# A change to a kernel

A Trainium2 kernel in Tile. Each change is traced through the code before it is run; then its result is given, and at the end why.

## The kernel

This version passes the check below. Parts that the changes do not touch are left out, as marked.

~~~python
from contextlib import ExitStack
import numpy as np
import concourse.bass as bass
import concourse.tile as tile
from concourse import mybir
from concourse._compat import with_exitstack
F32 = mybir.dt.float32
I32 = mybir.dt.int32
AF = mybir.ActivationFunctionType
ALU = mybir.AluOpType
AX = mybir.AxisListType
PSUM = bass.MemoryType.PSUM
DRAM = bass.MemoryType.DRAM
PE = mybir.EngineType.PE
P = 128
W = 256
HEADS = 4
DH = 32
NREL = 23
# ... lines 20 to 26 stand in the diff
    ident = np.eye(P, dtype=np.float32)
    gavg = np.zeros((P, P), np.float32)
    for g in range(P // 4):
        gavg[4 * g : 4 * g + 4, 4 * g : 4 * g + 4] = 0.25
    kb = np.zeros((HEADS, 32, 6, 10), np.float32)
    for c in range(10):
        kb[:, c, :, c] = 1.0
    for r in range(6):
        kb[:, 10 + r, r, :] = 1.0
    kb[:, 16, :, 6:] = NEG
    kb[:, 17, :, :4] = NEG
# ... lines 38 to 48 stand in the diff
    return {
        "c_ident": ident,
        "c_sel": sel.reshape(P, P),
# ... lines 52 to 58 stand in the diff
        self.nc, self.glob, self.small, self.gavg, self.ns = nc, glob, small, gavg, ns
    def new(self, name, tag):
        return self.glob.tile([P, self.ns * 4, 6], F32, tag=tag, name=name)
    def chunk(self, st, n, t):
        for c in range(t.shape[1] // 2):
            self.nc.vector.bn_stats(
                st[:, n + c, :], t[:, 2 * c : 2 * c + 2, :].rearrange("p a w -> p (a w)")
            )
    def group(self, st, ps_pool, name):
        nc, glob, small, gavg = self.nc, self.glob, self.small, self.gavg
        mv = small.tile([P, 2], F32, tag="mv", name=f"mv_{name}")
        nc.vector.bn_aggr(mv, st.rearrange("p n k -> p (n k)"))
        pm = ps_pool.tile([P, 512], F32, tag="pj", name=f"pm_{name}")
        nc.tensor.matmul(pm[:, 0:1], gavg, mv[:, 0:1], start=True, stop=True)
        mean = glob.tile([P, 1], F32, tag=f"mean_{name}", name=f"mean_{name}")
        nc.vector.tensor_copy(mean, pm[:, 0:1])
        d = small.tile([P, 1], F32, tag="d", name=f"d_{name}")
        nc.vector.tensor_sub(d, mv[:, 0:1], mean)
        q = small.tile([P, 1], F32, tag="q", name=f"q_{name}")
        nc.vector.tensor_mul(q, d, d)
        nc.vector.tensor_add(q, q, mv[:, 1:2])
        pv = ps_pool.tile([P, 512], F32, tag="pj", name=f"pv_{name}")
        nc.tensor.matmul(pv[:, 0:1], gavg, q, start=True, stop=True)
        v = small.tile([P, 1], F32, tag="v", name=f"v_{name}")
        nc.vector.tensor_scalar(v, pv[:, 0:1], 1e-5, None, ALU.add)
        sd = small.tile([P, 1], F32, tag="sd", name=f"sd_{name}")
        nc.scalar.activation(sd, v, AF.Sqrt)
        r0 = small.tile([P, 1], F32, tag="r0", name=f"r0_{name}")
        nc.vector.reciprocal(r0, sd)
        nc.vector.tensor_mul(r0, r0, v)
        nc.vector.tensor_add(r0, r0, sd)
        nc.vector.tensor_scalar(r0, r0, 0.5, None, ALU.mult)
# ... lines 91 to 97 stand in the diff
    NS = H // 8
    NU = 2 * NB * NS
    with ExitStack() as l0:
        cst = l0.enter_context(tc.tile_pool(name="f_cst", bufs=1))
        ps_pj = l0.enter_context(tc.tile_pool(name="f_pj", bufs=2, space=PSUM))
        ps_s = l0.enter_context(tc.tile_pool(name="f_s", bufs=1, space=PSUM))
        ps_o = l0.enter_context(tc.tile_pool(name="f_o", bufs=1, space=PSUM))
        def cload(name, src, shape):
            t = cst.tile(shape, F32, tag=f"f_{name}", name=f"f_{name}")
            nc.sync.dma_start(t, src)
# ... lines 108 to 116 stand in the diff
        wvT = wqkvT[:, 2 * P : 3 * P]
        xn = [cst.tile([P, 2, 2, XC, 6], F32, tag=f"f_xn{i}", name=f"f_xn{i}") for i in range(2)]
        kt = [
            [cst.tile([P, 2, XC, 6], F32, tag=f"f_kt{r}{i}", name=f"f_kt{r}{i}") for i in range(2)]
            for r in range(2)
        ]
# ... lines 123 to 138 stand in the diff
                norm.chunk(st_x[0], 4 * s, t)
# ... lines 140 to 146 stand in the diff
            norm.chunk(st_x[b], 2 * c, t)
        def load_rows(k):
            b, s = divmod(k, NS)
            t = rawp.tile([P, 10, W], F32, tag="raw", name=f"f_raw_{k}")
            n = min(10, H - 8 * s)
            nc.sync.dma_start(t[:, 0:n, :], x[b, :, 8 * s : 8 * s + n, :])
            raws[k] = t
        def normalise(k):
            b, s = divmod(k, NS)
            if s == 0:
                norms[b] = norm.group(st_x[b], ps_pj, f"x{b}")
                st_y[b] = norm.new(f"st_y{b}", tags[(2 * b + 2) % 3])
                if b + 1 < NB:
                    st_x[b + 1] = norm.new(f"st_x{b + 1}", tags[(2 * b + 1) % 3])
            mean, rstd = norms[b]
            cur, prev = xn[k % 2], xn[(k + 1) % 2]
            cells = cur.rearrange("p r c j i -> p (r c) j i")
            if s == 0:
                nc.gpsimd.memset(cells[:, :, :, 0:1], 0.0)
                lo = 0
            else:
# ... lines 168 to 170 left out
                lo = 1
            hi = min(10, H - 8 * s) // 2
            rows = raws[k].rearrange("p (i r) (j c) -> p c r j i", r=2, c=2)
            for c in range(2):
                nc.vector.tensor_scalar(
                    cur[:, :, c, 1:129, 1 + lo : 1 + hi], rows[:, c, :, :, lo:hi], mean, rstd,
                    ALU.subtract, ALU.mult,
                )
            if hi < 5:
                nc.gpsimd.memset(cells[:, :, :, 1 + hi : 6], 0.0)
        def keys(u):
# ... lines 182 to 285 stand in the diff
            if half == 0:
                x1s[0] = x1p.tile([P, 4, W], F32, tag="x1", name=f"f_x1_{u}")
            x1 = x1s[0]
            py = ps_pj.tile([P, 512], F32, tag="pj", name=f"f_py_{u}_{half}")
            nc.tensor.matmul(py, woT, ots.pop((u, half)), start=True, stop=True)
            for c in range(2):
                cols = slice(P * half + c, P * half + P, 2)
                nc.vector.tensor_tensor(
                    x1[:, :, cols],
                    py[:, 256 * c : 256 * c + 256].rearrange("p (m t) -> p t m", t=4),
                    raws[k][:, r:8:2, cols], ALU.add,
                )
            if half == 1:
                nc.gpsimd.dma_start(x1_d[b][s][:, r:8:2, :], x1)
# ... lines 300 to 341 stand in the diff
    NS = H // 8
    with ExitStack() as l1:
        cst = l1.enter_context(tc.tile_pool(name="f_l1c", bufs=1))
        rawp = l1.enter_context(tc.tile_pool(name="f_raw1", bufs=4))
        tp = l1.enter_context(tc.tile_pool(name="f_t1", bufs=2))
        wk = l1.enter_context(tc.tile_pool(name="f_wk1", bufs=2))
        ps_pj = l1.enter_context(tc.tile_pool(name="f_ps_pj1", bufs=1, space=PSUM))
        ps_a = l1.enter_context(tc.tile_pool(name="f_ps_a", bufs=2, space=PSUM))
        ps_g = l1.enter_context(tc.tile_pool(name="f_ps_g", bufs=1, space=PSUM))
        ps_b = l1.enter_context(tc.tile_pool(name="f_ps_b", bufs=1, space=PSUM))
        w1 = cst.tile([P, 5, P], F32, tag="w1", name="w1")
        nc.sync.dma_start(w1, io["w1T"])
        w3 = cst.tile([P, 3], F32, tag="w3", name="w3")
        nc.sync.dma_start(w3, io["w3"])
        w4 = cst.tile([P, 3, 32], F32, tag="w4", name="w4")
        nc.sync.dma_start(w4, io["w4g"])
        sel = cst.tile([P, P], F32, tag="sel", name="sel")
        nc.sync.dma_start(sel, io["c_sel"])
        xn = [cst.tile([P, 12, 260], F32, tag=f"xm{i}", name=f"xm{i}") for i in range(2)]
        for i in range(2):
            nc.gpsimd.memset(xn[i], 0.0)
        raws = {}
        def load_rows1(b, s):
            if s == 0:
                pre = rawp.tile([P, 8, W], F32, tag="raw", name=f"raw1_{b}_pre")
                nc.sync.dma_start(pre[:, 5:8, :], x1_d[b][0][:, 0:3, :])
                raws[b, -1] = pre
            t = rawp.tile([P, 8, W], F32, tag="raw", name=f"raw1_{b}_{s}")
            nc.sync.dma_start(t[:, 0:5, :], x1_d[b][s][:, 3:8, :])
            if s + 1 < NS:
                nc.sync.dma_start(t[:, 5:8, :], x1_d[b][s + 1][:, 0:3, :])
            raws[b, s] = t
        def normalise1(b, s, k, mean, rstd):
            cur, prev = xn[k % 2], xn[(k + 1) % 2]
            if s == 0:
                nc.gpsimd.memset(cur[:, 0:1, :], 0.0)
                nc.vector.tensor_scalar(
                    cur[:, 1:4, 2 : 2 + W], raws[b, -1][:, 5:8, :], mean, rstd, ALU.subtract, ALU.mult
                )
            else:
                nc.gpsimd.tensor_copy(cur[:, 0:4, :], prev[:, 8:12, :])
            n = 8 if s + 1 < NS else 5
            nc.vector.tensor_scalar(
                cur[:, 4 : 4 + n, 2 : 2 + W], raws[b, s][:, 0:n, :], mean, rstd, ALU.subtract, ALU.mult
# ... lines 386 to 388 left out
        norms = {}
# ... lines 390 to 397 left out
        for k in range(NB * NS):
            b, s = divmod(k, NS)
            xt = xn[k % 2]
            t1 = tp.tile([P, 10, W], F32, tag="t1", name=f"t1_{k}")
            if s == 0:
                nc.gpsimd.memset(t1[:, 0:1, :], 0.0)
                pa = ps_a.tile([P, 512], F32, tag="a", name=f"a_{k}_first")
# ... lines 405 to 415 left out
            for j in (2, 4, 6, 8):
                n = 1 if j == 8 and s + 1 == NS else 2
                pa = ps_a.tile([P, 512], F32, tag="a", name=f"a_{k}_{j}")
# ... lines 419 to 424 left out
            pg = ps_g.tile([P, 512], F32, tag="g", name=f"g_{k}")
            for tap in range(3):
                for j in range(4):
                    nc.tensor.matmul(
                        pg[32 * j : 32 * j + 32, :], w4[:, tap, :],
                        xt[:, 2 * j + 1 : 2 * j + 3, 2 * tap : 2 * tap + W],
                        start=tap == 0, stop=tap == 2,
                    )
            t4 = wk.tile([P, 512], F32, tag="t4", name=f"t4_{k}")
            nc.scalar.copy(t4, pg)
            t3 = wk.tile([P, 8, W], F32, tag="t3", name=f"t3_{k}")
            nc.scalar.activation(t3, t1[:, 0:8, :], AF.Copy, scale=w3[:, 0:1])
            for tap in (1, 2):
                nc.vector.scalar_tensor_tensor(
                    t3, t1[:, tap : tap + 8, :], w3[:, tap : tap + 1], t3, ALU.mult, ALU.add
                )
            y = wk.tile([P, 8, W], F32, tag="y", name=f"y_{k}")
            for j in range(4):
                pb = ps_b.tile([P, 512], F32, tag=f"b{j}", name=f"b_{k}_{j}")
# ... lines 444 to 450 left out
            nc.gpsimd.tensor_tensor(y[:, 0:3, :], y[:, 0:3, :], raws[b, s - 1][:, 5:8, :], ALU.add)
            nc.gpsimd.tensor_tensor(y[:, 3:8, :], y[:, 3:8, :], raws[b, s][:, 0:5, :], ALU.add)
            nc.gpsimd.dma_start(out[b, :, 8 * s : 8 * s + 8, :], y)
            del raws[b, s - 1]
            if k + 1 < NB * NS:
                start_strip(k + 1)
def kernel_body(tc, io, out):
    nc = tc.nc
    NB, _, H, _ = io["x"].shape
    NS = H // 8
    with ExitStack() as ctx:
        glob = ctx.enter_context(tc.tile_pool(name="f_glob", bufs=1))
        dram = ctx.enter_context(tc.tile_pool(name="f_dram", bufs=1, space=DRAM))
        small = ctx.enter_context(tc.tile_pool(name="f_small", bufs=4))
        gavg = glob.tile([P, P], F32, tag="f_gavg", name="f_gavg")
        nc.sync.dma_start(gavg, io["c_gavg"])
        x1_d = [
            [dram.tile([P, 8, W], F32, tag=f"f_x1_{b}_{s}", name=f"f_x1_{b}_{s}") for s in range(NS)]
            for b in range(NB)
        ]
# ... lines 471 to 496 stand in the diff
        nc.tensor.matmul(total[0:1, 0:1], both, ones, start=True, stop=True)
        good = glob.tile([1, 1], I32, tag="good", name="good")
        nc.vector.tensor_copy(good, total[0:1, 0:1])
    return good
@with_exitstack
def tile_halo_attention_then_conv(ctx: ExitStack, tc: tile.TileContext, io, out):
    nc = tc.nc
    x = io["x"]
    NB, _, H, _ = x.shape
    NS = H // 8
    glob = ctx.enter_context(tc.tile_pool(name="glob", bufs=1))
    dram = ctx.enter_context(tc.tile_pool(name="dram", bufs=1, space=DRAM))
    small = ctx.enter_context(tc.tile_pool(name="small", bufs=4))
    def load(name, src, shape):
        t = glob.tile(shape, F32, tag=name, name=name)
        nc.sync.dma_start(t, src)
        return t
    ident = load("ident", io["c_ident"], [P, P])
    gavg = load("gavg", io["c_gavg"], [P, P])
    x1_d = [
        [dram.tile([P, 8, W], F32, tag=f"x1_{b}_{s}", name=f"x1_{b}_{s}") for s in range(NS)]
        for b in range(NB)
    ]
    def new_stats(name, tag):
        return glob.tile([P, NS * 4, 6], F32, tag=tag, name=name)
# ... lines 522 to 524 left out
    def group_norm(st, ps_pool, name):
        mv = small.tile([P, 2], F32, tag="mv", name=f"mv_{name}")
        nc.vector.bn_aggr(mv, st.rearrange("p n k -> p (n k)"))
        pm = ps_pool.tile([P, 512], F32, tag="pj", name=f"pm_{name}")
        nc.tensor.matmul(pm[:, 0:1], gavg, mv[:, 0:1], start=True, stop=True)
        mean = glob.tile([P, 1], F32, tag=f"mean_{name}", name=f"mean_{name}")
        nc.vector.tensor_copy(mean, pm[:, 0:1])
        d = small.tile([P, 1], F32, tag="d", name=f"d_{name}")
        nc.vector.tensor_sub(d, mv[:, 0:1], mean)
        q = small.tile([P, 1], F32, tag="q", name=f"q_{name}")
        nc.vector.tensor_mul(q, d, d)
        nc.vector.tensor_add(q, q, mv[:, 1:2])
        pv = ps_pool.tile([P, 512], F32, tag="pj", name=f"pv_{name}")
        nc.tensor.matmul(pv[:, 0:1], gavg, q, start=True, stop=True)
        v = small.tile([P, 1], F32, tag="v", name=f"v_{name}")
# ... lines 540 to 550 left out
    st_x, st_y = {0: new_stats("st_x0", "st0")}, {}
    with ExitStack() as l0:
        cst = l0.enter_context(tc.tile_pool(name="l0c", bufs=1))
        ps_pj = l0.enter_context(tc.tile_pool(name="ps_pj", bufs=3, space=PSUM))
        ps_s = l0.enter_context(tc.tile_pool(name="ps_s", bufs=2, space=PSUM))
        ps_t = l0.enter_context(tc.tile_pool(name="ps_t", bufs=1, space=PSUM))
        ps_o = l0.enter_context(tc.tile_pool(name="ps_o", bufs=1, space=PSUM))
        def cload(name, src, shape):
            t = cst.tile(shape, F32, tag=name, name=name)
            nc.sync.dma_start(t, src)
            return t
# ... lines 562 to 566 left out
        wkT = wqkvT[:, P : 2 * P]
        wvT = wqkvT[:, 2 * P : 3 * P]
        wb = cst.tile([P, 4, 8, HEADS, 32], F32, tag="wb", name="wb")
        xn = [cst.tile([P, 12, XW], F32, tag=f"xn{i}", name=f"xn{i}") for i in range(2)]
        kt = [cst.tile([P, 4, 6, 130], F32, tag=f"kt{i}", name=f"kt{i}") for i in range(2)]
# ... lines 572 to 575 left out
        vt = [cst.tile([P, 4, HEADS, 33], F32, tag=f"vt{i}", name=f"vt{i}") for i in range(3)]
# ... lines 577 to 589 left out
        sp = setup.enter_context(tc.tile_pool(name="setup", bufs=1))
        wq_nat = sp.tile([P, P], F32, tag="wq_nat", name="wq_nat")
        nc.sync.dma_start(wq_nat, io["w_q"])
        relT = sp.tile([P, 2 * NREL], F32, tag="relT", name="relT")
        nc.sync.dma_start(relT, io["relT"])
        g_rel = sp.tile([P, HEADS, 2 * NREL], F32, tag="g_rel", name="g_rel")
        for h in range(HEADS):
            pg = ps_pj.tile([P, 512], F32, tag="pj", name=f"pg_{h}")
# ... lines 598 to 603 left out
        for t1 in range(4):
# ... lines 605 to 618 left out
        x1p = l0.enter_context(tc.tile_pool(name="x1", bufs=3))
        wk = l0.enter_context(tc.tile_pool(name="wk", bufs=2))
        def stats_chunk(b, c):
            t = rawp.tile([P, 4, W], F32, tag="sx", name=f"sx_{b}_{c}", bufs=2)
            nc.sync.dma_start(t, x[b, :, 4 * c : 4 * c + 4, :])
            chunk_stats(st_x[b], 2 * c, t)
        raws = {}
        def load_rows(b, s):
            if s == 0:
                pre = rawp.tile([P, 2, W], F32, tag="pre", name=f"raw_{b}_pre", bufs=1)
                nc.sync.dma_start(pre, x[b, :, 0:2, :])
                raws[b, -1] = pre
            t = rawp.tile([P, 8, W], F32, tag="raw", name=f"raw_{b}_{s}")
            n = min(8, H - 8 * s - 2)
            nc.sync.dma_start(t[:, 0:n, :], x[b, :, 8 * s + 2 : 8 * s + 2 + n, :])
            raws[b, s] = t
        def normalise(b, s, k, mean, rstd):
            cur, prev = xn[k % 2], xn[(k + 1) % 2]
            if s == 0:
                nc.gpsimd.memset(cur[:, 0:2, :], 0.0)
                nc.vector.tensor_scalar(
                    cur[:, 2:4, 2 : 2 + W], raws[b, -1], mean, rstd, ALU.subtract, ALU.mult
                )
            else:
                nc.gpsimd.tensor_copy(cur[:, 0:4, 0:260], prev[:, 8:12, 0:260])
            n = min(8, H - 8 * s - 2)
            nc.vector.tensor_scalar(
                cur[:, 4 : 4 + n, 2 : 2 + W], raws[b, s][:, 0:n, :], mean, rstd, ALU.subtract, ALU.mult
            )
            if n < 8:
                nc.gpsimd.memset(cur[:, 4 + n : 12, :], 0.0)
        def keys(b, s, k):
            cur, prev = kt[k % 2], kt[(k + 1) % 2]
            xt = xn[k % 2]
            if s > 0:
                nc.gpsimd.tensor_copy(cur[:, :, 0:2, :], prev[:, :, 4:6, :])
            for ab in range(4):
                r, c = ab // 2, ab % 2
                for lo, hi in ((0, 2), (2, 6)) if s == 0 else ((2, 6),):
                    n = hi - lo
                    pk = ps_pj.tile([P, 512], F32, tag="pj", name=f"pk_{k}_{ab}_{lo}")
                    nc.tensor.matmul(
                        pk[:, : n * P], wkT, xt[:, 2 * lo + r : 2 * hi : 2, 2 + c : 2 + W : 2],
                        start=True, stop=True,
                    )
                    nc.scalar.copy(
                        cur[:, ab, lo:hi, 1:129], pk[:, : n * P].rearrange("p (r c) -> p r c", c=P)
                    )
# ... lines 667 to 671 left out
        def biases(k):
            xv = xn[k % 2].rearrange("p r (k c) -> p r c k", c=16)
            for t1 in range(4):
                pa = ps_pj.tile([P, 512], F32, tag="pj", name=f"pa_{k}_{t1}")
                for v in range(8):
                    col = 2 + 8 * (v // 4) + 2 * (v % 4)
                    c, k0 = col % 16, col // 16
                    nc.tensor.matmul(
                        pa[:, 64 * v : 64 * v + 64],
                        wb[:, t1, v].rearrange("p h r -> p (h r)"),
                        xv[:, 2 + 2 * t1 : 4 + 2 * t1, c : c + 2, k0 : k0 + NPAIR],
                        start=True, stop=True,
                    )
                for h in range(HEADS):
                    nc.scalar.copy(
                        abd[32 * h : 32 * h + 16, :, :, h, t1, :].rearrange("p k n v -> p (k n) v"),
                        pa[32 * h : 32 * h + 16, :].rearrange("p (v m) -> p m v", v=8),
                    )
        def queries(k, ab):
            r, c = ab // 2, ab % 2
            pq = ps_pj.tile([P, 512], F32, tag="pj", name=f"pq_{k}_{ab}")
            nc.tensor.matmul(
                pq, wq_s, xn[k % 2][:, 2 + r : 10 : 2, 2 + c : 2 + W : 2], start=True, stop=True
            )
            for h in range(HEADS):
                nc.scalar.copy(
                    qbd[ab % 2][32 * h : 32 * h + 32, :, h].rearrange("p n t v -> p t n v"),
                    pq[32 * h : 32 * h + 32, :].rearrange("p (t n v) -> p t n v", t=4, v=8),
                )
        def values(i):
            k, g = divmod(i, 8)
            ab, half = divmod(g, 2)
            pv = ps_pj.tile([P, 512], F32, tag="pj", name=f"pv_{i}")
            for j in range(8):
                r0 = 64 * (j % 2)
                nc.tensor.matmul(
                    pv[r0 : r0 + 60, P * (j // 2) : P * (j // 2) + P],
                    xu[ab % 2][:, 8 * half + j].rearrange("p r c -> p (r c)"), wvT, start=True, stop=True,
                )
            for r0 in (0, 64):
                (nc.vector.tensor_copy if r0 else nc.scalar.copy)(
                    vt[i % 3][r0 : r0 + 60, :, :, 0:32],
                    pv[r0 : r0 + 60, :].rearrange("p (j h d) -> p j h d", j=4, h=HEADS),
                )
        def scores(i):
            k, g = divmod(i, 8)
            ab, half = divmod(g, 2)
            ps = ps_s.tile([P, 8, 64], F32, tag="s", name=f"s_{i}")
            for j in range(8):
                c0 = 8 * (8 * half + j)
                dst = ps[:, j, 0:60]
                nc.tensor.matmul(
                    dst, qbd[ab % 2][:, 8 * half + j].rearrange("p h t v -> p (h t v)"),
                    kt[k % 2][:, ab, :, c0 : c0 + 10], start=True, stop=False,
                )
                nc.tensor.matmul(
                    dst, abd[:, ab, 8 * half + j].rearrange("p h t v -> p (h t v)"), kb,
                    start=False, stop=True,
                )
            mx = wk.tile([P, 8, 1], F32, tag="mx", name=f"mx_{i}")
            nc.vector.tensor_reduce(mx, ps[:, :, 0:60], AX.X, ALU.max)
            p = pt[i % 3]
            nc.vector.tensor_tensor(p[:, :, 0:60], ps[:, :, 0:60], mx.to_broadcast([P, 8, 60]), ALU.subtract)
            nc.scalar.activation(p[:, :, 0:60], p[:, :, 0:60], AF.Exp)
        pts = {}
# ... lines 737 to 747 left out
        po = {}
        def attend(i):
            half = i % 2
            if half == 0:
                for par in range(2):
                    po[par] = ps_o.tile([P, 8, 33], F32, tag=f"o{par}", name=f"o_{i}_{par}")
            t = pts.pop(i)
            v = vt[i % 3]
            for j in range(4):
                for par in range(2):
                    r0 = 64 * par
                    for h in range(HEADS):
                        nc.tensor.matmul(
                            po[par][32 * h : 32 * h + 32, 4 * half + j, :],
                            t[r0 : r0 + 60, j, 32 * h : 32 * h + 32],
                            v[r0 : r0 + 60, j, h, :],
                            start=True, stop=True,
                        )
        ots = {}
        def head_outputs(i):
            on = wk.tile([P, 8, 2, 32], F32, tag="on", name=f"on_{i}", bufs=1)
            for par in range(2):
                rc = wk.tile([P, 8, 1], F32, tag="rc", name=f"rc_{i}_{par}")
                nc.vector.reciprocal(rc, po[par][:, :, 32:33])
                nc.vector.tensor_tensor(
                    on[:, :, par, :], po[par][:, :, 0:32], rc.to_broadcast([P, 8, 32]), ALU.mult
                )
            ot = wk.tile([P, 512], F32, tag="ot", name=f"ot_{i}")
            nc.vector.transpose(ot, on.rearrange("p a b d -> p (a b d)"))
            ots[i] = ot
        x1s = {}
# ... lines 779 to 786 left out
            py = ps_pj.tile([P, 512], F32, tag="pj", name=f"py_{i}")
# ... lines 788 to 801 left out
        norms = {}
# ... lines 803 to 811 left out
        last = NB * NS * 8
# ... lines 813 to 842 left out
    with ExitStack() as l1:
        cst = l1.enter_context(tc.tile_pool(name="l1c", bufs=1))
        rawp = l1.enter_context(tc.tile_pool(name="raw1", bufs=4))
        tp = l1.enter_context(tc.tile_pool(name="t1", bufs=2))
        wk = l1.enter_context(tc.tile_pool(name="wk1", bufs=2))
        ps_pj = l1.enter_context(tc.tile_pool(name="ps_pj1", bufs=1, space=PSUM))
        ps_a = l1.enter_context(tc.tile_pool(name="ps_a", bufs=3, space=PSUM))
# ... lines 850 to 856 left out
        xn = [cst.tile([P, 12, 260], F32, tag=f"xm{i}", name=f"xm{i}") for i in range(2)]
        for i in range(2):
            nc.gpsimd.memset(xn[i], 0.0)
        raws = {}
# ... lines 861 to 870 left out
        def normalise1(b, s, k, mean, rstd):
            cur, prev = xn[k % 2], xn[(k + 1) % 2]
# ... lines 873 to 885 left out
        norms = {}
# ... lines 887 to 894 left out
        for k in range(NB * NS):
            b, s = divmod(k, NS)
            xt = xn[k % 2]
            t1 = tp.tile([P, 10, W], F32, tag="t1", name=f"t1_{k}")
            if s == 0:
                nc.gpsimd.memset(t1[:, 0:1, :], 0.0)
                pa = ps_a.tile([P, 512], F32, tag="a", name=f"a_{k}_first")
# ... lines 902 to 906 left out
                nc.scalar.copy(t1[:, 1, :], pa[:, 0:W])
            else:
                nc.gpsimd.tensor_copy(t1[:, 0:2, :], t1s[k - 1][:, 8:10, :])
            t1s[k] = t1
            if s + 1 == NS:
                nc.gpsimd.memset(t1[:, 9:10, :], 0.0)
            for j in (2, 4, 6, 8):
                n = 1 if j == 8 and s + 1 == NS else 2
                pa = ps_a.tile([P, 512], F32, tag="a", name=f"a_{k}_{j}")
                for tap in range(5):
                    nc.tensor.matmul(
                        pa[:, : n * W], w1[:, tap, :], xt[:, j - 2 + tap : j - 2 + tap + n, 2 : 2 + W],
                        start=tap == 0, stop=tap == 4,
                    )
                nc.scalar.copy(t1[:, j : j + n, :].rearrange("p r w -> p (r w)"), pa[:, : n * W])
            t3 = wk.tile([P, 8, W], F32, tag="t3", name=f"t3_{k}")
            nc.scalar.activation(t3, t1[:, 0:8, :], AF.Copy, scale=w3[:, 0:1])
            for tap in (1, 2):
                nc.vector.scalar_tensor_tensor(
                    t3, t1[:, tap : tap + 8, :], w3[:, tap : tap + 1], t3, ALU.mult, ALU.add
                )
            y = wk.tile([P, 8, W], F32, tag="y", name=f"y_{k}")
            for j in range(0, 8, 2):
                pb = ps_b.tile([P, 512], F32, tag="b", name=f"b_{k}_{j}")
                for tap in range(3):
                    nc.tensor.matmul(
                        pb, w4[:, tap, :], xt[:, j + 1 : j + 3, 2 * tap : 2 * tap + W],
# ... lines 934 to 938 left out
                )
            nc.gpsimd.tensor_tensor(y[:, 0:3, :], y[:, 0:3, :], raws[b, s - 1][:, 5:8, :], ALU.add)
            nc.gpsimd.tensor_tensor(y[:, 3:8, :], y[:, 3:8, :], raws[b, s][:, 0:5, :], ALU.add)
            nc.gpsimd.dma_start(out[b, :, 8 * s : 8 * s + 8, :], y)
            del raws[b, s - 1]
            if k + 1 < NB * NS:
                start_strip(k + 1)
def lay_out(inputs):
    c = np.ascontiguousarray
    w_qkv = np.asarray(inputs["L0_conv_W_qkv"])
# ... lines 949 to 963 stand in the diff
        "w_qkvT": c(w_qkv.T),
# ... lines 965 to 972 stand in the diff
        "w4g": c(np.pad(w4, ((0, 0), (0, 0), (0, 32 - w4.shape[-1])))),
        **host_constants(),
    }
def kernel(**inputs):
    import concourse.bacc as bacc
    from concourse.bass_utils import run_bass_kernel_spmd
    arrays = lay_out(inputs)
    nc = bacc.Bacc("TRN2", target_bir_lowering=False, num_devices=1)
    io = {
# ... lines 982 to 985 left out
    with tile.TileContext(nc) as tc:
        kernel_body(tc, io, out)
    r = run_bass_kernel_spmd(nc, [{f"in_{n}": a for n, a in arrays.items()}], core_ids=[0])
    return r.results[0]["out"]
~~~

## The check

Each version is built for the chip and then run in the instruction-level simulator with its race detector on. The run must end, and the outputs must be finite and agree with the reference within bounds. A version can fail by a data race, a semaphore race, a deadlock, NaN or inf, wrong values, a read of memory that it has not written, or a refusal by the build. The simulator fills memory that was never written with NaN and refuses most reads of bytes that still belong to an earlier tile. Tile gives a tile its slot at its first write; tiles of one tag take their slots in the order in which the code first writes them, while other ready work may be reordered; a deadlock over slots is found when the kernel is built.

## Change 1, to the kernel above

~~~diff
--- before.py
+++ after.py
@@ -20,7 +20,7 @@
 SCALE = DH ** -0.5
 NEG = -1.0e30
 NPAIR = 16
-XC = 130
+XC = 131
 XW = 272
 DEN_LOW, DEN_HIGH = 1.0e-24, 1.0e36
 def host_constants():
@@ -38,11 +38,22 @@
     flag = np.zeros((2, 4 * NPAIR * 4, 2, 4), np.float32)
     flag[0, :, 0] = 1.0
     flag[1, :, 1] = 1.0
-    mask = np.full((2, 64, 2), NEG, np.float32)
-    for key in range(60):
-        c = key // 6
-        mask[:, key, 0] = 0.0 if c < 6 else NEG
-        mask[:, key, 1] = 0.0 if c >= 4 else NEG
+    hot = np.zeros((HEADS, 32, 64), np.float32)
+    for key in range(64):
+        j, i = divmod(key, 6)
+        if key < 60:
+            if j < 6:
+                hot[:, j, key] = 1.0
+            if j >= 4:
+                hot[:, 6 + j - 4, key] = 1.0
+            hot[:, 12 + i, key] = 1.0
+        hot[:, 18, key] = 0.0 if j < 6 else NEG
+        hot[:, 19, key] = 0.0 if 4 <= j < 10 else NEG
+    keep = np.zeros((HEADS, 32, 2, 2), np.float32)
+    for e in range(2):
+        keep[:, 6 * e : 6 * e + 6, e, 0] = 1.0
+        keep[:, 12:18, e, 0] = 1.0
+        keep[:, 18 + e, e, 1] = 1.0
     sel = np.zeros((4, 32, P), np.float32)
     for ch in range(P):
         sel[:, ch % 8, ch] = 1.0
@@ -52,7 +63,8 @@
         "c_gavg": gavg,
         "c_kb": kb.reshape(P, 60),
         "c_flag": flag.reshape(2, 4 * NPAIR, 32),
-        "c_mask": mask.reshape(P, 2),
+        "c_hot": hot.reshape(P, 64),
+        "c_keep": keep.reshape(P, 4),
     }
 class Norms:
     def __init__(self, nc, glob, small, gavg, ns):
@@ -91,7 +103,7 @@
         rstd = glob.tile([P, 1], F32, tag=f"rstd_{name}", name=f"rstd_{name}")
         nc.vector.reciprocal(rstd, r0)
         return mean, rstd
-def attention_fast(tc, io, x1_d, norm, st_x, st_y, tags, rc_all):
+def attention_fast(tc, io, x1_d, norm, st_x, st_y, tags, ends):
     nc = tc.nc
     x = io["x"]
     NB, _, H, _ = x.shape
@@ -108,9 +120,8 @@
             return t
         wqkvT = cload("wqkvT", io["w_qkvT"], [P, 3 * P])
         woT = cload("woT", io["w_outT"], [P, P])
-        mask = cload("mask", io["c_mask"], [P, 2])
-        rw = cload("rw", io["rw"], [P, 8, 60])
-        rh = cload("rh", io["rh"], [P, 4, 60])
+        hot = cload("hot", io["c_hot"], [P, 64])
+        keep = cload("keep", io["c_keep"], [P, 4])
         wq_s = cst.tile([P, P], F32, tag="f_wq_s", name="f_wq_s")
         nc.scalar.mul(wq_s, wqkvT[:, 0:P], SCALE)
         wkT = wqkvT[:, P : 2 * P]
@@ -123,16 +134,40 @@
         vt = [
             cst.tile([P, NPAIR, HEADS, 33], F32, tag=f"f_vt{i}", name=f"f_vt{i}") for i in range(2)
         ]
-        sc = [ps_s.tile([P, 512], F32, tag=f"s{h}", name=f"f_s{h}") for h in range(HEADS)]
+        sc = [
+            [ps_s.tile([P, 2, 256], F32, tag=f"s{f}{g}", name=f"f_s{f}{g}") for g in range(2)]
+            for f in range(2)
+        ]
+        wb = cst.tile([P, 4, 4, HEADS, 32], F32, tag="f_wb", name="f_wb")
         for i in range(2):
             nc.gpsimd.memset(xn[i], 0.0)
             for r in range(2):
                 nc.gpsimd.memset(kt[r][i], 0.0)
             nc.gpsimd.memset(vt[i], 1.0)
-        for h in range(HEADS):
-            nc.vector.memset(sc[h], 0.0)
+        nc.gpsimd.memset(wb, 0.0)
         with ExitStack() as setup:
             sp = setup.enter_context(tc.tile_pool(name="f_setup", bufs=6))
+            wq_nat = sp.tile([P, P], F32, tag="wq_nat", name="f_wq_nat", bufs=1)
+            nc.sync.dma_start(wq_nat, io["w_q"])
+            relT = sp.tile([P, 2 * NREL], F32, tag="relT", name="f_relT", bufs=1)
+            nc.sync.dma_start(relT, io["relT"])
+            g_rel = sp.tile([P, HEADS, 2 * NREL], F32, tag="g_rel", name="f_g_rel", bufs=1)
+            for h in range(HEADS):
+                pg = ps_pj.tile([P, 512], F32, tag="pj", name=f"f_pg_{h}")
+                nc.tensor.matmul(
+                    pg[:, : 2 * NREL], wq_nat[32 * h : 32 * h + 32, :],
+                    relT[32 * h : 32 * h + 32, :], start=True, stop=True,
+                )
+                nc.scalar.mul(g_rel[:, h, :], pg[:, : 2 * NREL], SCALE)
+            for t in range(4):
+                o = 11 - 2 * t
+                nc.scalar.copy(wb[:, t, 0, :, 0:6], g_rel[:, :, o : o + 11 : 2])
+                nc.scalar.copy(wb[:, t, 0, :, 6:12], g_rel[:, :, o : o + 11 : 2])
+                for t1 in range(1, 4):
+                    nc.scalar.copy(wb[:, t, t1, :, 0:12], wb[:, t, 0, :, 0:12])
+                o = NREL + 11 - 2 * t
+                for t2 in range(4):
+                    nc.scalar.copy(wb[:, t2, t, :, 12:18], g_rel[:, :, o : o + 11 : 2])
             for s in range(NS):
                 t = sp.tile([P, 8, W], F32, tag="sx", name=f"f_sx_0_{s}")
                 nc.sync.dma_start(t, x[0, :, 8 * s : 8 * s + 8, :])
@@ -140,7 +175,7 @@
         rawp = l0.enter_context(tc.tile_pool(name="f_raw", bufs=4))
         x1p = l0.enter_context(tc.tile_pool(name="f_x1", bufs=2))
         wk = l0.enter_context(tc.tile_pool(name="f_wk", bufs=2))
-        raws, norms, qs, pts, ots, x1s, po = {}, {}, {}, {}, {}, {}, {}
+        raws, norms, qs, cfs, pts, ots, x1s, pos, rcs = ({} for _ in range(9))
         def stats_chunk(b, c):
             t = rawp.tile([P, 4, W], F32, tag="sx", name=f"f_sx_{b}_{c}", bufs=2)
             nc.sync.dma_start(t, x[b, :, 4 * c : 4 * c + 4, :])
@@ -182,104 +217,127 @@
             k, r = divmod(u, 2)
             s = k % NS
             cur, prev, xt = kt[r][k % 2], kt[r][(k + 1) % 2], xn[k % 2]
+            def part(c, lo, hi):
+                n = hi - lo
+                pk = ps_pj.tile([P, 512], F32, tag="pj", name=f"f_pk_{u}_{c}_{lo}")
+                nc.tensor.matmul(
+                    pk[:, : n * P], wkT, xt[:, r, c, 1:129, lo:hi], start=True, stop=True
+                )
+                nc.scalar.copy(
+                    cur[:, c, 1:129, lo:hi], pk[:, : n * P].rearrange("p (j i) -> p j i", i=n)
+                )
             if s > 0:
                 nc.gpsimd.tensor_copy(cur[:, :, :, 0:2], prev[:, :, :, 4:6])
-            for c in range(2):
-                for lo, hi in ((0, 2), (2, 6)) if s == 0 else ((2, 6),):
-                    n = hi - lo
-                    pk = ps_pj.tile([P, 512], F32, tag="pj", name=f"f_pk_{u}_{c}_{lo}")
-                    nc.tensor.matmul(
-                        pk[:, : n * P], wkT, xt[:, r, c, 1:129, lo:hi], start=True, stop=True
-                    )
-                    nc.scalar.copy(
-                        cur[:, c, 1:129, lo:hi], pk[:, : n * P].rearrange("p (j i) -> p j i", i=n)
-                    )
+            parts = [(c, 0, 2) for c in range(2)] if s == 0 else []
+            return [lambda p=p: part(*p) for p in parts + [(c, 2, 6) for c in range(2)]]
         def queries(u):
             k, r = divmod(u, 2)
             q = wk.tile([P, 2, 512], F32, tag="q", name=f"f_q_{u}")
             qs[u] = q
-            for c in range(2):
+            def part(c):
                 pq = ps_pj.tile([P, 512], F32, tag="pj", name=f"f_pq_{u}_{c}")
                 nc.tensor.matmul(
                     pq, wq_s, xn[k % 2][:, r, c, 1:129, 1:5], start=True, stop=True
                 )
                 nc.scalar.copy(q[:, c, :], pq)
-        def values(u):
+            return [lambda c=c: part(c) for c in range(2)]
+        def coefficients(k, t2):
+            if t2 == 0:
+                cfs[k] = wk.tile([P, 2, 2, 512], F32, tag="cf", name=f"f_cf_{k}")
+            cf = cfs[k].rearrange("p r c (n e b t) -> p e b t (r c n)", e=2, b=4, t=4)
+            pa = ps_pj.tile([P, 512], F32, tag="pj", name=f"f_pa_{k}_{t2}")
+            def part(t1):
+                nc.tensor.matmul(
+                    pa[:, P * t1 : P * t1 + P], wb[:, t2, t1].rearrange("p h x -> p (h x)"),
+                    xn[k % 2][:, :, :, 1 + t2 : 129 : 4, 1 + t1], start=True, stop=True,
+                )
+                if t1 == 3:
+                    for e in range(2):
+                        nc.scalar.activation(
+                            cf[:, e, t2], pa.rearrange("p (t m e) -> p e t m", t=4, e=2)[:, e],
+                            AF.Identity, bias=keep[:, 2 * e + 1 : 2 * e + 2],
+                            scale=keep[:, 2 * e : 2 * e + 1],
+                        )
+            return [lambda t=t: part(t) for t in range(4)]
+        def values(u, j):
             k, r = divmod(u, 2)
-            xt = xn[k % 2]
-            for j in range(4):
-                pv = ps_pj.tile([P, 512], F32, tag="pj", name=f"f_pv_{u}_{j}")
-                for n in range(4):
-                    for c in range(2):
-                        col = 8 * (4 * j + n)
-                        nc.tensor.matmul(
-                            pv[64 * c : 64 * c + 60, P * n : P * n + P],
-                            xt[:, r, c, col : col + 10].rearrange("p j i -> p (j i)"), wvT, start=True, stop=True,
-                        )
+            xt = xn[k % 2].rearrange("p r c j i -> p r c (j i)")
+            pv = ps_pj.tile([P, 512], F32, tag="pj", name=f"f_pv_{u}_{j}")
+            def part(n):
                 for c in range(2):
-                    (nc.scalar.copy if c and j > 1 else nc.vector.tensor_copy)(
-                        vt[u % 2][64 * c : 64 * c + 60, 4 * j : 4 * j + 4, :, 0:32],
-                        pv[64 * c : 64 * c + 60].rearrange("p (n h d) -> p n h d", n=4, h=HEADS),
-                    )
-        def scores(u):
+                    o = 48 * (4 * j + n)
+                    nc.tensor.matmul(
+                        pv[64 * c : 64 * c + 64, P * n : P * n + P], xt[:, r, c, o : o + 64], wvT,
+                        start=True, stop=True,
+                    )
+                if n == 3:
+                    nc.scalar.copy(
+                        vt[u % 2][:, 4 * j : 4 * j + 4, :, 0:32],
+                        pv.rearrange("p (n h d) -> p n h d", n=4, h=HEADS),
+                    )
+            return [lambda n=n: part(n) for n in range(4)]
+        lanes = [(h, c) for h in range(HEADS) for c in range(2)]
+        def scores(u, half):
             k, r = divmod(u, 2)
-            q = qs.pop(u).rearrange("p c (n v t) -> p c n v t", n=NPAIR, v=8)
-            lanes = [(h, c) for h in range(HEADS) for c in range(2)]
-            def lane(h, c):
-                return (
-                    sc[h][64 * c : 64 * c + 60].rearrange("p (n v t) -> p n v t", n=NPAIR, v=8),
-                    q[32 * h : 32 * h + 32, c],
-                    slice(32 * h, 32 * h + 32),
-                )
-            def mm(out, w, m, start, stop):
-                nc.tensor.matmul(out, w, m, start=start, stop=stop, skip_group_check=True)
-            for v in range(8):
+            def biases():
                 for h, c in lanes:
-                    o, m, rows = lane(h, c)
-                    mm(o[:, :, v], rw[rows, v, :], m[:, :, v], v == 0, False)
-            for t in range(4):
+                    rows = slice(32 * h, 32 * h + 32)
+                    nc.tensor.matmul(
+                        sc[half][h // 2][64 * c : 64 * c + 64, h % 2], hot[rows, :],
+                        cfs[k][rows, r, c, 256 * half : 256 * half + 256],
+                        start=h % 2 == 0, stop=False, skip_group_check=True,
+                    )
+            def part(n):
+                m = 8 * half + n
                 for h, c in lanes:
-                    o, m, rows = lane(h, c)
-                    mm(o[:, :, :, t], rh[rows, t, :], m[:, :, :, t], False, False)
-            for n in range(NPAIR):
-                for h, c in lanes:
-                    o, m, rows = lane(h, c)
-                    keys_n = kt[r][k % 2][rows, c, 8 * n : 8 * n + 10].rearrange("p j i -> p (j i)")
-                    mm(o[:, n], keys_n, m[:, n], False, n == NPAIR - 1)
-        def numerators(u):
-            p = wk.tile([P, HEADS, 512], F32, tag="p", name=f"f_p_{u}")
-            pts[u] = p
-            for h in range(HEADS):
-                for e in range(2):
-                    nc.scalar.activation(
-                        p[:, h].rearrange("p (n e q) -> p n e q", e=2, q=16)[:, :, e],
-                        sc[h].rearrange("p (n e q) -> p n e q", e=2, q=16)[:, :, e],
-                        AF.Exp, bias=mask[:, e : e + 1],
-                    )
+                    rows = slice(32 * h, 32 * h + 32)
+                    nc.tensor.matmul(
+                        sc[half][h // 2][64 * c : 64 * c + 64, h % 2, 32 * n : 32 * n + 32],
+                        kt[r][k % 2].rearrange("p c j i -> p c (j i)")[rows, c, 48 * m : 48 * m + 64],
+                        qs[u][rows, c, 32 * m : 32 * m + 32],
+                        start=False, stop=n == 7, skip_group_check=True,
+                    )
+                if n == 7:
+                    p = wk.tile([P, HEADS, 256], F32, tag=f"p{half}", name=f"f_p_{u}_{half}")
+                    pts[u, half] = p
+                    for g in range(2):
+                        nc.scalar.activation(p[:, 2 * g : 2 * g + 2, :], sc[half][g], AF.Exp)
+            return [biases] + [lambda n=n: part(n) for n in range(8)]
         def attend(u, half):
-            for c in range(2):
-                po[c] = ps_o.tile([P, 8, 33], F32, tag=f"o{c}", name=f"f_o_{u}_{half}_{c}")
-            p, v = pts[u], vt[u % 2]
-            for n in range(8):
-                m = 8 * half + n
+            p, v = pts.pop((u, half)), vt[u % 2]
+            po = [
+                ps_o.tile([P, 8, 33], F32, tag=f"o{c}", name=f"f_o_{u}_{half}_{c}")
+                for c in range(2)
+            ]
+            def part(n):
                 for c in range(2):
-                    rows = slice(64 * c, 64 * c + 60)
+                    rows = slice(64 * c, 64 * c + 64)
                     for h in range(HEADS):
                         nc.tensor.matmul(
-                            po[c][32 * h : 32 * h + 32, n, :], p[rows, h, 32 * m : 32 * m + 32],
-                            v[rows, m, h, :], start=True, stop=True,
+                            po[c][32 * h : 32 * h + 32, n, :], p[rows, h, 32 * n : 32 * n + 32],
+                            v[rows, 8 * half + n, h, :], start=True, stop=True,
                         )
-        def head_outputs(u, half):
+                if n == 7:
+                    head_outputs(u, half, po)
+            return [lambda n=n: part(n) for n in range(8)]
+        def head_outputs(u, half, po):
+            k, r = divmod(u, 2)
+            if (r, half) == (0, 0):
+                rcs[0] = wk.tile([P, 8, 8, 1], F32, tag="rc", name=f"f_rc_{k}")
             on = wk.tile([P, 2, 8, 32], F32, tag="on", name=f"f_on_{u}_{half}")
             for c in range(2):
-                rc = rc_all[:, 2 * (2 * u + half) + c]
+                rc = rcs[0][:, 4 * r + 2 * half + c]
                 nc.vector.reciprocal(rc, po[c][:, :, 32:33])
                 nc.vector.tensor_tensor(
                     on[:, c], po[c][:, :, 0:32], rc.to_broadcast([P, 8, 32]), ALU.mult
                 )
-            ot = wk.tile([P, 512], F32, tag=f"ot{half}", name=f"f_ot_{u}_{half}")
+            ot = wk.tile([P, 512], F32, tag=f"ot{half}", name=f"f_ot_{u}_{half}", bufs=1)
             nc.vector.transpose(ot, on.rearrange("p c n d -> p (c n d)"))
             ots[u, half] = ot
+            if (r, half) == (1, 1):
+                flat = rcs[0].rearrange("p a b c -> p (a b c)")
+                nc.vector.tensor_reduce(ends[:, 0, k : k + 1], flat, AX.X, ALU.max)
+                nc.vector.tensor_reduce(ends[:, 1, k : k + 1], flat, AX.X, ALU.min)
         def project(u, half):
             k, r = divmod(u, 2)
             b, s = divmod(k, NS)
@@ -300,42 +358,59 @@
                 norm.chunk(st_y[b], 4 * s + 2 * r, x1)
                 if r == 1:
                     del raws[k]
+        def merge(small, large):
+            done = 0
+            for i, f in enumerate(small):
+                f()
+                upto = (i + 1) * len(large) // len(small)
+                for g in large[done:upto]:
+                    g()
+                done = upto
+            for g in large[done:]:
+                g()
         load_rows(0)
         load_rows(1)
         with tc.manual_schedule(engines={PE}):
             normalise(0)
-            keys(0)
-            queries(0)
-            values(0)
+            merge(keys(0) + queries(0), [])
+            for t2 in range(4):
+                merge(coefficients(0, t2), [])
+            for j in range(2):
+                merge(values(0, j), [])
             for u in range(NU + 1):
                 k, r = divmod(u, 2)
                 b, s = divmod(k, NS)
-                if u < NU:
-                    if r == 0:
-                        if k + 2 < NB * NS:
-                            load_rows(k + 2)
-                        if k + 1 < NB * NS:
-                            normalise(k + 1)
-                    scores(u)
-                    numerators(u)
-                    if b + 1 < NB and s + 1 < NS:
-                        stats_chunk(b + 1, 2 * s + r)
-                        if u < 2:
-                            stats_chunk(b + 1, 2 * NS - 2 + u)
-                if u + 1 < NU:
-                    values(u + 1)
-                if u > 0:
-                    project(u - 1, 0)
-                    project(u - 1, 1)
-                if u < NU:
-                    attend(u, 0)
-                    head_outputs(u, 0)
-                    if u + 1 < NU:
-                        queries(u + 1)
-                        keys(u + 1)
-                    attend(u, 1)
-                    head_outputs(u, 1)
-                    del pts[u]
+                now, later = u < NU, u + 1 < NU
+                if now and r == 0:
+                    if k + 2 < NB * NS:
+                        load_rows(k + 2)
+                    if k + 1 < NB * NS:
+                        normalise(k + 1)
+                if now and b + 1 < NB and s + 1 < NS:
+                    stats_chunk(b + 1, 2 * s + r)
+                    if u < 2:
+                        stats_chunk(b + 1, 2 * NS - 2 + u)
+                more = now and k + 1 < NB * NS
+                merge(
+                    scores(u, 0) if now else [],
+                    (values(u, 2) if now else []) + (queries(u + 1) if later else []),
+                )
+                merge(
+                    attend(u - 1, 1) if u > 0 else [],
+                    ([lambda: project(u - 1, 0)] if u > 0 else [])
+                    + (values(u, 3) if now else []) + (coefficients(k + 1, 2 * r) if more else []),
+                )
+                merge(
+                    scores(u, 1) if now else [],
+                    (values(u + 1, 0) if later else []) + (keys(u + 1) if later else []),
+                )
+                merge(
+                    attend(u, 0) if now else [],
+                    (values(u + 1, 1) if later else [])
+                    + ([lambda: project(u - 1, 1)] if u > 0 else [])
+                    + (coefficients(k + 1, 2 * r + 1) if more else []),
+                )
+                qs.pop(u, None)
 def convolutions_fast(tc, io, x1_d, norm, st_y, out):
     nc = tc.nc
     NB, _, H, _ = io["x"].shape
@@ -471,26 +546,25 @@
         norm = Norms(nc, glob, small, gavg, NS)
         tags = ("f_st0", "f_st1", "f_st2")
         st_x, st_y = {0: norm.new("f_st_x0", tags[0])}, {}
-        rc_all = glob.tile([P, 8 * NB * NS, 8, 1], F32, tag="rc_all", name="rc_all")
-        attention_fast(tc, io, x1_d, norm, st_x, st_y, tags, rc_all)
-        good = in_range(tc, glob, rc_all)
+        ends = glob.tile([P, 2, NB * NS], F32, tag="f_ends", name="f_ends")
+        attention_fast(tc, io, x1_d, norm, st_x, st_y, tags, ends)
+        good = in_range(tc, glob, ends)
         convolutions_fast(tc, io, x1_d, norm, st_y, out)
         count = nc.values_load(good, min_val=0, max_val=P)
     with tc.If(count < P):
         tile_halo_attention_then_conv(tc, io, out)
-def in_range(tc, glob, rc_all):
+def in_range(tc, glob, ends):
     nc = tc.nc
     with ExitStack() as ctx:
         sp = ctx.enter_context(tc.tile_pool(name="f_range", bufs=1))
         ps = ctx.enter_context(tc.tile_pool(name="f_range_ps", bufs=1, space=PSUM))
-        flat = rc_all.rearrange("p a b c -> p (a b c)")
-        ends = sp.tile([P, 2], F32, tag="ends", name="ends")
-        nc.vector.tensor_reduce(ends[:, 0:1], flat, AX.X, ALU.max)
-        nc.vector.tensor_reduce(ends[:, 1:2], flat, AX.X, ALU.min)
-        nc.vector.tensor_scalar(ends[:, 0:1], ends[:, 0:1], 1.0 / DEN_LOW, None, ALU.is_le)
-        nc.vector.tensor_scalar(ends[:, 1:2], ends[:, 1:2], 1.0 / DEN_HIGH, None, ALU.is_ge)
+        span = sp.tile([P, 2], F32, tag="span", name="span")
+        nc.vector.tensor_reduce(span[:, 0:1], ends[:, 0, :], AX.X, ALU.max)
+        nc.vector.tensor_reduce(span[:, 1:2], ends[:, 1, :], AX.X, ALU.min)
+        nc.vector.tensor_scalar(span[:, 0:1], span[:, 0:1], 1.0 / DEN_LOW, None, ALU.is_le)
+        nc.vector.tensor_scalar(span[:, 1:2], span[:, 1:2], 1.0 / DEN_HIGH, None, ALU.is_ge)
         both = sp.tile([P, 1], F32, tag="both", name="both")
-        nc.vector.tensor_mul(both, ends[:, 0:1], ends[:, 1:2])
+        nc.vector.tensor_mul(both, span[:, 0:1], span[:, 1:2])
         ones = sp.tile([P, 1], F32, tag="ones", name="ones")
         nc.vector.memset(ones, 1.0)
         total = ps.tile([P, 512], F32, tag="total", name="total")
@@ -949,15 +1023,6 @@
     rel = np.concatenate(
         [np.asarray(inputs["L0_conv_rel_width"]).T, np.asarray(inputs["L0_conv_rel_height"]).T], axis=1
     )
-    rw = np.zeros((DH, 8, 10, 6), np.float32)
-    rh = np.zeros((DH, 4, 10, 6), np.float32)
-    for v in range(8):
-        for j in range(10):
-            if 0 <= 11 + 2 * (j - v) < NREL:
-                rw[:, v, j, :] = rel[:, 11 + 2 * (j - v)][:, None]
-    for t1 in range(4):
-        for j in range(6):
-            rh[:, t1, :, j] = rel[:, NREL + 11 + 2 * (j - t1)][:, None]
     w4 = np.asarray(inputs["L1_conv_w4"])[:, :, 0, :]
     return {
         "x": c(np.asarray(inputs["x"])),
@@ -965,8 +1030,6 @@
         "w_q": c(w_qkv[:P]),
         "w_outT": c(np.asarray(inputs["L0_conv_W_out"]).T),
         "relT": c(np.tile(rel, (HEADS, 1))),
-        "rw": c(np.tile(rw.reshape(1, DH, 8, 60), (HEADS, 1, 1, 1)).reshape(P, 8, 60)),
-        "rh": c(np.tile(rh.reshape(1, DH, 4, 60), (HEADS, 1, 1, 1)).reshape(P, 4, 60)),
         "w1T": c(np.asarray(inputs["L1_conv_w1"])[:, :, :, 0].transpose(1, 2, 0)),
         "w3": c(np.asarray(inputs["L1_conv_w3"])[:, 0, :, 0]),
         "w4": c(np.tile(w4, (1, 1, P // w4.shape[-1]))),
~~~

### Trace

1. The hunks in order.
- `XC` 130 to 131: `xn`, `kt` get 786 elements per plane.
- `hot` [P,64] and `keep` [P,4] replace `mask`, `rw`, `rh` (host dict, `cload`, `lay_out`); `ends` replaces `rc_all`.
- `sc`: four PSUM tiles [P,2,256], tags `s00`..`s11`, their memsets removed; `wb` new.
- Setup: `wq_nat`, `relT`, `g_rel`, `pg` (tag `pj`), copies into `wb`.
- `keys`, `queries`, `values`, `scores`, `attend` return closures; `coefficients` new (tag `cf`, `pa` on `pj`); key windows 60 to 64; tags `p0`, `p1`, `rc`; `ot` at `bufs=1`.
- `merge`, a new loop order, and `in_range` on `ends`.

2. PSUM count. `f_pj` 2 banks, `sc` 4 tiles of 2×256×4 = 2048 B, `o0`, `o1`: 8 of 8 banks.

3. SBUF growth per partition. `xn` 2×12576, `kt` 4×6288, `vt` 2×8448, `wb` 8192, weights about 3 KiB: roughly 77 KiB. Raw 4×10240 + 2×4096, `x1` 8192: 56 KiB. `wk`: `q` 8, `cf` 16, `p0`/`p1` 16, `on` 4, `ot` 4, `rc` 0.5: 48.5 KiB. Sum 182 KiB. `glob`, held throughout: three stats tags of NS×96 B, `gavg`, `ends`; H is not printed, at NS=32 about 10 KiB. That is near 192 of about 208 KiB, outside the 5 KiB margin. Setup pool: 48 KiB plus under 2 KiB, closed before `rawp` opens.

4. Widened windows in bounds? `o = 48*(4j+n)` peaks at 720, end 784 ≤ 786; with 130 the plane had 780. `kt` at m=15 gives the same 720:784. The four extra elements are column 8m+10, rows 0..3: real data or the zeros of `memset(xn[i])` and `memset(kt[r][i])`. All finite.

5. `sc` lost its memset: is anything unwritten read? `biases` writes `sc[half][g][64c:64c+64, h%2]`: both c give 128 partitions, both h give 512 columns. Exp reads the whole tile, all of it written.

6. Accumulation flags. Lane order (0,0),(0,1),(1,0),(1,1) for g=0. (0,0) and (0,1) carry `start=True`, on quadrants 0-1 and 2-3. The Trainium skill, PSUM — Partial Sum Buffer, says that the first-matmul flag clears the bits of the whole bank on the quadrants written, and that later groups on disjoint columns find clear bits and overwrite. So (1,c) overwrites columns 256:512, and the `part(n)` matmuls add. The sums are right if the order holds.

7. Row tiles sharing a bank. Before, `sc[h]` was one bank per head, written only from rows `32h:32h+32`. Now `sc[half][h // 2]` takes h=0 with operands `hot[0:32]`, `cfs[k][0:32]` and h=1 with `hot[32:64]`, `cfs[k][32:64]`. The Trainium skill, TensorE: Matmul & The Clock Gate, says the row tile comes from the operands' start partition and that K=32 matmuls in distinct row groups run concurrently, starting a few ns apart. For u=0, half=0, `biases` emits:
- (0,0): row 0, bank `s00`, partitions 0:64, columns 0:256
- (0,1): row 0, partitions 64:128
- (1,0): row 32, bank `s00`, partitions 0:64, columns 256:512
- (1,1): row 32, partitions 64:128

(0,0) and (1,0) write one bank and the same quadrants from different row tiles, with one matmul between them, itself on another column tile. Each streams 256 columns. The same PSUM page states that different row tiles must not access one bank at once, that software has to synchronise them, and that it raises the collision error at four or more columns.

8. Does anything order the pair? Both sit on the PE queue, and Tile gives two TensorE instructions queue order only, which is not enough across row tiles; giving each row tile its own PSUM tile avoids this. The columns are disjoint. `skip_group_check=True` is named for the accumulation group and adds no wait. No other engine's access lies between them. The pattern recurs in every `part(n)` (32 columns each), for h=2,3 in bank `s01`, and on every trip to u=NU−1. This is a bank conflict on every schedule.

9. Other PE writes with the same question. `attend`: `po[c]` is written only from rows `64c:64c+64`, one tile per c. `values`, `coefficients`: K=128, one row tile. Setup `pg`: a fresh `pj` tile per h; reuse of a slot follows the `scalar.mul` that reads it. Only `sc` mixes row tiles.

10. `pj` slots (2) under fixed PE order. Tiles are first written inside the closures. In merge 2, small has 8 entries and large has 9: project, four `values` parts, four `coefficients` parts, run in list order. `pv` completes with its copy before `pa` is first written. Merge 4: `pv`, `py`, `pa`, likewise sequential. At u=0 the empty small list skips the loop and `large[0:]` runs. No tile waits for a reader emitted later.

11. Single and double slots. `ot0` (`bufs=1`): written merge 4 of u, read by `project(u,0)` in merge 2 of u+1, rewritten merge 4 of u+1. `ot1`: written at the end of merge 2 of u+1, read in merge 4 of u+1. In merge 4 `project(u-1,1)` pops (u−1,1), present. `cf`: k+1 first written at u=2k, k last read at u=2k+1; two live. `rc`: k first written merge 4 of 2k, reduced merge 2 of 2k+2, before `rcs[0]` is replaced. `raws`: `load_rows(k+2)` with k−1, k, k+1 live is four slots. No deadlock.

12. `vt` timing. `values(u+1,0)` in merge 3 overwrites `vt[(u+1)%2]` blocks 0:4; `attend(u-1,1)` read blocks 8:16 in merge 2. `values(u,2)` and `(u,3)` write `vt[u%2]` 8:16 before `attend(u,1)` in u+1. `attend(u,0)` needs blocks 0:8, written in u−1. `values(u,2)` at u=2k+1 reads `xn[k%2]`, overwritten only by `normalise(k+2)` at u=2k+2. Program order holds.

13. Arithmetic. `cf` column = 32n+16e+4b+t; `pa` column t1·128 + (r,c,32 columns at step 4), and column index 4i+t2 with i=2n+e gives v=4e+t2. Width bias for e=0: key j, index 11+2(j−t2), from o=11−2t. For e=1: key j=4+i', v=4+t2, index 11+2(i'−t2), the copy in 6:12. Slice `o:o+11:2` has 6 entries, range 5..21. Row 18+e gets 1 through the bias, and `hot` rows 18, 19 mask keys 60..63 (j=10) with NEG; exp gives 0. `wb` rows 18:32 are zero. `ends` is written for every k by the (1,1) call, the last at u=NU. The values agree with the old `rw`, `rh`.

14. Weighing. Space, bounds, slots and arithmetic close. The one fault is step 7-8: heads h and h+1 write the same bank and quadrants of `sc` from different row tiles with queue order only, first met in `biases` of u=0. A builder refusal of that pattern is possible but not shown by any printed line. The forecast is a PSUM bank conflict reported as a data race.

Verdict before the run: it fails with a data race (chance of passing: 17 in 100).

### Result

The version failed with a data race.

~~~text
PsumBankConflict: PSUM bank conflict (core 0): PE WRITE(f_s00_161) and the earlier PE WRITE(f_s00_161) both use PSUM bank 2, partitions 0-31, and nothing orders them: the earlier instruction is PE instruction #45 and engine PE is only synchronized with PE instructions through #28. PSUM collision: two Tensor Engine matmuls from different row tiles (stationary operands at SBUF partitions 0 and 32, tiling mode 32x64) write the same PSUM bank quadrant (partitions 0-63 and 0-63) without ordering. The PE array runs different row tiles of one tiling mode concurrently; on trn2 this is NRT error 1004 (PSUM_COLLISION) at 4 or more fp32 columns per matmul and silently wrong sums at 1-2 columns.
Prior Instruction I-551 :  PE Matmult wait:S[DMAHW3_49]>=16 out=[dt.float32@f_s00_161_set:[[512, 64], [1, 256]]] in=[dt.float32@f_cf_0_487_set:[[2048, 32], [1, 256]], dt.float32@f_hot_147_set:[[64, 32], [1, 64]]] start_tensor_calc=True stop_tensor_calc=False tile_size=(32, 64) tile_position=(0, 0) 
Current Instruction I-553 :  PE Matmult out=[dt.float32@f_s00_161_set+256:[[512, 64], [1, 256]]] in=[dt.float32@f_cf_0_487_set+65536:[[2048, 32], [1, 256]], dt.float32@f_hot_147_set+2048:[[64, 32], [1, 64]]] start_tensor_calc=False stop_tensor_calc=False tile_size=(32, 64) tile_position=(32, 0) 
~~~

## Trying a fix

Steps 7 and 8 found this. Bank 2 is `f_s00`. I-551 is head 0 with `hot` partition 0, `tile_position=(0, 0)`; I-553 is head 1, partition 32, output offset 256. `h // 2` pairs them. One bank per head supplies separation without waits, and must also cover `part(n)` and `f_s01`, `f_s10`, `f_s11`.

~~~diff
--- before.py
+++ after.py
@@ -135,8 +135,5 @@
             cst.tile([P, NPAIR, HEADS, 33], F32, tag=f"f_vt{i}", name=f"f_vt{i}") for i in range(2)
         ]
-        sc = [
-            [ps_s.tile([P, 2, 256], F32, tag=f"s{f}{g}", name=f"f_s{f}{g}") for g in range(2)]
-            for f in range(2)
-        ]
+        sc = [ps_s.tile([P, 2, 256], F32, tag=f"s{h}", name=f"f_s{h}") for h in range(HEADS)]
         wb = cst.tile([P, 4, 4, HEADS, 32], F32, tag="f_wb", name="f_wb")
         for i in range(2):
@@ -284,7 +281,7 @@
                     rows = slice(32 * h, 32 * h + 32)
                     nc.tensor.matmul(
-                        sc[half][h // 2][64 * c : 64 * c + 64, h % 2], hot[rows, :],
+                        sc[h][64 * c : 64 * c + 64, half], hot[rows, :],
                         cfs[k][rows, r, c, 256 * half : 256 * half + 256],
-                        start=h % 2 == 0, stop=False, skip_group_check=True,
+                        start=True, stop=False, skip_group_check=True,
                     )
             def part(n):
@@ -293,5 +290,5 @@
                     rows = slice(32 * h, 32 * h + 32)
                     nc.tensor.matmul(
-                        sc[half][h // 2][64 * c : 64 * c + 64, h % 2, 32 * n : 32 * n + 32],
+                        sc[h][64 * c : 64 * c + 64, half, 32 * n : 32 * n + 32],
                         kt[r][k % 2].rearrange("p c j i -> p c (j i)")[rows, c, 48 * m : 48 * m + 64],
                         qs[u][rows, c, 32 * m : 32 * m + 32],
@@ -301,6 +298,6 @@
                     p = wk.tile([P, HEADS, 256], F32, tag=f"p{half}", name=f"f_p_{u}_{half}")
                     pts[u, half] = p
-                    for g in range(2):
-                        nc.scalar.activation(p[:, 2 * g : 2 * g + 2, :], sc[half][g], AF.Exp)
+                    for h in range(HEADS):
+                        nc.scalar.activation(p[:, h, :], sc[h][:, half], AF.Exp)
             return [biases] + [lambda n=n: part(n) for n in range(8)]
         def attend(u, half):
~~~

Each score bank now has one row tile, `32h`, and the count stays 2 + 4 + 2 = 8 banks. The halves share a bank, so `start=True` in half 1 clears the bits of half 0; its sums are complete and their data stays. Tile orders `Exp` and the matmuls on that bank, and each wait points to earlier work, so no cycle appears. The `attend` and `pj` banks keep one row tile. The remaining risk is a fault that the early stop hid. Chance of passing: 86 in 100.

The patched version passed the check.

The run bears out one bank per head, and the patch cures the fault; it was not run on a chip. Given up are separate banks per half: `Exp` of one half and the other half's matmuls now share a bank, which Tile serialises. "The `attend` and `pj` banks keep one row tile" is false for `pj`: in setup `pg` uses rows `32 * h` on two slots, separated by `nc.scalar.mul`. No other place needs mending.

## Why change 1 failed

The deciding rule is in the message and in the Trainium skill, PSUM — Partial Sum Buffer: different row tiles of one tiling mode must not write one bank quadrant at once, disjoint columns or not, and software has to order them. Before the change `sc[h]` gave each head its own bank, and the two values of c used different quadrants.

A chip would be harmed: at four or more fp32 columns per matmul, here 256 and 32, message and skill page both give error 1004 (not run on a chip).

The trace in hindsight. Step 7 decided it by listing the `biases` lanes and naming the pair in bank `s00`; step 8 showed that nothing orders them. Step 3 rested on a guess, "at NS=32", since H is not printed; the build accepted the space. The first result settles step 14's doubt: the builder did not refuse the pattern, the simulator reported it. Both versions were built, so neither has a slot deadlock (steps 10, 11). Step 13's arithmetic ran to the end only in the patched version, whose values passed. The flags of step 6 were not tested to the end as written, because the patched version sets `start=True` on every `biases` matmul.

To carry over. When a change packs the outputs of several heads into one PSUM tile, compare the SBUF start partitions of the operands of every matmul that writes it. Different row tiles that write the same bank quadrant can collide even on disjoint columns, unless something more than PE queue order orders one write after the other.
